# A change to a kernel

A Trainium2 kernel in raw Bass. Each change is traced through the code before it is run; then its result is given, and at the end why.

## The inputs

From the reference program:

~~~python
kernel_name = 'mk_xattn_seq_d4_seqx_r4_c09a52'
~~~

The reference program's inputs, by name, type and shape:

~~~text
x: float32 [8, 112, 256]
ctx_1024: float32 [8, 375, 256]
mask_Bx1xSxS2_ff0: float32 [8, 1, 112, 375]
L0_xattn_sa_ln_g: float32 [256]
L0_xattn_sa_ln_b: float32 [256]
L0_xattn_sa_in_w: float32 [768, 256]
L0_xattn_sa_in_b: float32 [768]
L0_xattn_sa_out_w: float32 [256, 256]
L0_xattn_sa_out_b: float32 [256]
L0_xattn_ca_q_ln_g: float32 [256]
L0_xattn_ca_q_ln_b: float32 [256]
L0_xattn_ca_kv_ln_g: float32 [256]
L0_xattn_ca_kv_ln_b: float32 [256]
L0_xattn_ca_in_w: float32 [768, 256]
L0_xattn_ca_in_b: float32 [768]
L0_xattn_ca_out_w: float32 [256, 256]
L0_xattn_ca_out_b: float32 [256]
L0_xattn_moe_ln_g: float32 [256]
L0_xattn_moe_ln_b: float32 [256]
L0_xattn_router_w: float32 [8, 256]
L0_xattn_router_b: float32 [8]
L0_xattn_e_fc1_w: float32 [8, 1024, 256]
L0_xattn_e_fc1_b: float32 [8, 1024]
L0_xattn_e_fc2_w: float32 [8, 256, 1024]
L0_xattn_e_fc2_b: float32 [8, 256]
L1_xattn_ln1a_g: float32 [256]
L1_xattn_ln1a_b: float32 [256]
L1_xattn_ln1b_g: float32 [256]
L1_xattn_ln1b_b: float32 [256]
L1_xattn_ln2a_g: float32 [256]
L1_xattn_ln2a_b: float32 [256]
L1_xattn_ln2b_g: float32 [256]
L1_xattn_ln2b_b: float32 [256]
L1_xattn_sa_qw: float32 [256, 256]
L1_xattn_sa_qb: float32 [256]
L1_xattn_sa_kw: float32 [256, 256]
L1_xattn_sa_kb: float32 [256]
L1_xattn_sa_vw: float32 [256, 256]
L1_xattn_sa_vb: float32 [256]
L1_xattn_sa_pw: float32 [256, 256]
L1_xattn_sa_pb: float32 [256]
L1_xattn_ca_qw: float32 [256, 256]
L1_xattn_ca_qb: float32 [256]
L1_xattn_ca_kw: float32 [256, 256]
L1_xattn_ca_kb: float32 [256]
L1_xattn_ca_vw: float32 [256, 256]
L1_xattn_ca_vb: float32 [256]
L1_xattn_ca_pw: float32 [256, 256]
L1_xattn_ca_pb: float32 [256]
L1_xattn_m1_w1: float32 [256, 1024]
L1_xattn_m1_b1: float32 [1024]
L1_xattn_m1_w2: float32 [1024, 256]
L1_xattn_m1_b2: float32 [256]
L1_xattn_m2_w1: float32 [256, 1024]
L1_xattn_m2_b1: float32 [1024]
L1_xattn_m2_w2: float32 [1024, 256]
L1_xattn_m2_b2: float32 [256]
L2_xattn_s1: float32 [256]
L2_xattn_wq_c: float32 [256, 16, 64]
L2_xattn_wk_c: float32 [256, 4, 64]
L2_xattn_wv_c: float32 [256, 4, 64]
L2_xattn_wo_c: float32 [1024, 256]
L2_xattn_s2: float32 [256]
L2_xattn_w1_1: float32 [256, 2048]
L2_xattn_w2_1: float32 [1024, 256]
L2_xattn_s3: float32 [256]
L2_xattn_wq_s: float32 [256, 16, 64]
L2_xattn_wk_s: float32 [256, 4, 64]
L2_xattn_wv_s: float32 [256, 4, 64]
L2_xattn_wo_s: float32 [1024, 256]
L2_xattn_s4: float32 [256]
L2_xattn_w1_2: float32 [256, 2048]
L2_xattn_w2_2: float32 [1024, 256]
L3_xattn_ln1_w: float32 [256]
L3_xattn_ln2_w: float32 [256]
L3_xattn_Wq: float32 [256, 1024]
L3_xattn_Wk: float32 [256, 256]
L3_xattn_Wv: float32 [256, 256]
L3_xattn_Wo: float32 [1024, 256]
L3_xattn_Wgate: float32 [256, 1024]
L3_xattn_Wup: float32 [256, 1024]
L3_xattn_Wdown: float32 [1024, 256]
~~~

## The kernel

This version passes the check below. Parts that the changes do not touch are left out, as marked.

~~~python
from contextlib import ExitStack
import numpy as np
import concourse.bass as bass
from concourse import mybir
F32 = mybir.dt.float32
I32 = mybir.dt.int32
ALU = mybir.AluOpType
ACT = mybir.ActivationFunctionType
AX_X = mybir.AxisListType.X
P = 128
B, S, D = 8, 112, 256
T = 375
KC, KP = 3, 125
H, HG = 16, 4
DC = D // P
E, FF = 8, 1024
FC = FF // P
HALF = B // 2 * S
NEG = -1.0e30
class Attn:
    def __init__(self, name, dh, cross, kind, eps, norm_ctx=False, mask=None, qk=None, qkv_bias=False, out_bias=None,
                 reads_ctx=False):
        self.name, self.dh, self.cross, self.kind, self.eps = name, dh, cross, kind, eps
        self.norm_ctx, self.mask, self.qk, self.qkv_bias, self.out_bias = norm_ctx, mask, qk, qkv_bias, out_bias
        self.reads_ctx = reads_ctx
        self.nk = T if cross else S
        self.kp = KP if cross else S
        self.kc = KC if cross else 1
        self.cq = H * dh // P
        self.keys_first = qk == "norm"
        self.heads = 1 if cross and not self.keys_first else HG
        self.units = 4 * self.kc if self.keys_first else H // self.heads
        self.gu = self.units // 4
        self.no = 1 if dh == 16 else 2
        self.wg = 1 if dh == 16 else 2
        self.lag = 3 if cross else 2
        self.nprobs = 4
        self.s_banks = 4 if cross else 2
        self.w_banks = [7] if cross else [7, 2]
        self.out_step = 5 if cross else 3
        if self.keys_first:
            self.lag = 2 if cross else 1
            self.w_banks = [7, 5] if cross else [7, 5, 2, 3]
            self.out_step = 3 if cross else 2
        self.dve, self.pool = {}, {}
        if dh == 16 and cross:
            self.plan = {2: ["XT"], 4: ["CT0"], 6: ["Q0"], 8: ["CT1"], 9: ["Q1"], 11: ["K0"], 12: ["K1"], 13: ["V0"], 14: ["V1"]}
            self.dve = {0: ["norm"], 2: ["cnorm"]} if norm_ctx else {0: ["norm"]}
        elif dh == 16:
            self.plan = {1: ["XT"], 2: ["Q", "K0"], 3: ["V0"]}
            self.dve = {0: ["norm"], 1: ["stats"]} if reads_ctx else {0: ["norm"]}
        elif cross:
            self.plan = {2: ["CT0"], 3: ["CT1"], 4: ["XT"], 6: ["QP0"], 7: ["QP1"], 8: ["KP0"], 9: ["KP1"],
                         10: ["V0"], 11: ["V1"], 12: ["QT0"], 13: ["QT1"], 14: ["KT0"], 15: ["KT1"]}
            if qk == "norm":
                self.plan = {0: ["XT"], 1: ["QP0"], 2: ["QP1", "CT0"], 3: ["CT1"], 4: ["KP0"], 5: ["KP1"], 6: ["V0"], 7: ["V1"],
                             9: ["QT0"], 10: ["QT1"], 11: ["KT0", "KT1"]}
                self.dve = {0: ["norm"], 3: ["qsq"], 4: ["qss"], 5: ["ksq"], 6: ["kss"], 7: ["rsq", "qsc"], 8: ["ksc"]}
            else:
                self.plan = {4: ["XT"], 6: ["QP0"], 7: ["QP1"], 8: ["CT0"], 9: ["CT1"], 10: ["KP0"], 11: ["KP1"],
                             12: ["V0"], 13: ["V1"], 14: ["QT0", "QT1"], 15: ["KT0", "KT1"]}
                self.dve = {0: ["norm"], 2: ["cnorm"],
                            11: ["kr0"], 12: ["kr1"], 13: ["kr2"], 14: ["kr3"]}
                self.pool = {8: ["qr0"], 9: ["qr1"], 10: ["qr2"], 11: ["qr3"], 12: ["qr4"], 13: ["qr5"]}
        else:
            self.plan = {0: ["XT", "QP0", "QP1"], 1: ["KP0", "V0"], 3: ["QT0", "QT1", "KT0", "KT1"]}
            self.dve = {0: ["norm"], 1: ["qsq", "qss", "ksq", "kss", "rsq", "qsc", "ksc"]}
        self.pieces = [x for s in sorted(self.plan) for x in self.plan[s]]
        self.bank_of = {x: i % len(self.w_banks) for i, x in enumerate(self.pieces)}
        self.early = [x for s in sorted(self.plan) if s < self.out_step for x in self.plan[s]]
    def in_bank(self, bank, before=None):
        end = len(self.pieces) if before is None else self.pieces.index(before)
        return sum(self.bank_of[x] == bank for x in self.pieces[:end])
class Mlp:
    def __init__(self, name, kind, eps, act, out_bias=None, experts=1):
        self.name, self.kind, self.eps, self.act, self.out_bias, self.experts = name, kind, eps, act, out_bias, experts
BLOCKS = [
# ... lines 78 to 91 left out
NROWS = 6
class Batch:
    def __init__(self, i, o):
        self.i, self.o = i, o
    def __add__(self, k):
        return Batch(self.i, self.o + k)
def parity(m):
    return (m if isinstance(m, int) else m.o) % 2
def pair(m):
    return m // 2 if isinstance(m, int) else m.i + m.o // 2
def starts():
    at = dict(w=0, w0=0, w1=0, w2=0, w3=0, turn=0, pair=0, out=0, xn=0, cn=0, unit=0, masked=0, group=0, o=0, qk=0, ctx=0, mask=0, ff=0, hh=0, wat=0, wml=0)
    rows = []
    for blk in BLOCKS:
# ... lines 106 to 131 left out
START = starts()
def columns():
    at, n = {}, 0
    def put(name, width):
        nonlocal n
        at[name] = n
        n += width
    for blk in BLOCKS:
# ... lines 140 to 163 left out
COL, NCOL = columns()
def attn_width(blk):
    return DC * blk.cq * P + 2 * DC * D + blk.cq * D
def mlp_width(blk):
    return DC * FF * (1 if blk.act == "gelu" else 2) + FC * D + (FC if blk.experts > 1 else 0)
def build(nc, x, ctx, mask, consts, rows, b2, rbias, attn_w, mlp_w, out):
    with ExitStack() as es:
        def sb(name, shape, dt=F32):
            return es.enter_context(nc.sbuf_tensor(name, shape, dt))
        def sem(name):
            return es.enter_context(nc.semaphore(name))
        X = sb("X", [S, B, D])
# ... lines 176 to 207 left out
        oT = view["oT"].rearrange("p (c s) -> p c s", s=S)
# ... lines 209 to 213 left out
        G = arena[:, 0:FC * B * S].rearrange("p (f n) -> p f n", f=FC)
# ... lines 215 to 238 left out
        ps = es.enter_context(nc.psum_tensor("ps", [P, 8, 512], F32))
        S_BANK, T_BANK, O_BANK, W_BANK = 0, 4, 6, 7
        L_BANK = 4
# ... lines 242 to 251 left out
        w_done = [sem(f"w_done{w}") for w in range(4)]
        out_full, out_done = sem("out_full"), sem("out_done")
# ... lines 254 to 271 left out
        PREV_CROSS = {}
        last = None
        for n, blk in enumerate(BLOCKS):
# ... lines 275 to 277 left out
        ATTN = [n for n, blk in enumerate(BLOCKS) if isinstance(blk, Attn)]
        MLPS = [n for n, blk in enumerate(BLOCKS) if isinstance(blk, Mlp)]
        def wat_at(n):
            return (5 * FF // 2) * (ATTN.index(n) % 2) if BLOCKS[n].dh == 16 else 0
        def attn_weights(n):
            blk, o = BLOCKS[n], wat_at(n)
            dq = blk.cq * P
            wq = wat[:, o:o + DC * dq].rearrange("p (k n) -> p k n", k=DC)
            o += DC * dq
            wk = wat[:, o:o + DC * D].rearrange("p (k n) -> p k n", k=DC)
            o += DC * D
            wv = wat[:, o:o + DC * D].rearrange("p (k n) -> p k n", k=DC)
            o += DC * D
            wo = wat[:, o:o + blk.cq * D].rearrange("p (k n) -> p k n", k=blk.cq)
            return wq, wk, wv, wo
        WH = 4 * FF + FC
        def wml_half(n):
            return MLPS.index(n) % 2 if BLOCKS[n].act == "gelu" else 0
        def mlp_weights(n, half=None):
            blk = BLOCKS[n]
            o = WH * (wml_half(n) if half is None else half)
            w1n = FF * (1 if blk.act == "gelu" else 2)
            w1 = wml[:, o:o + DC * w1n].rearrange("p (k n) -> p k n", k=DC)
            o += DC * w1n
            w2 = wml[:, o:o + FC * D].rearrange("p (f n) -> p f n", f=FC)
            return w1, w2, wml[:, o + FC * D:o + FC * D + FC]
# ... lines 304 to 320 left out
        def head_of(u):
            return 8 * (u // 8) + 2 * (u % 4) + u // 4 % 2
        def batches(eng, body):
            body(0)
            with eng.Fori(0, B // 2 - 1) as i:
                body(Batch(i, 1))
                body(Batch(i, 2))
            body(B - 1)
            body(B)
        def count(base, per, b, k=0):
            if isinstance(b, int):
                return b * per + (base + k)
            return b.i * (2 * per) + max(b.o * per + base + k, 1)
        def more(b):
            return not isinstance(b, int) or b < B - 1
        def lagged(b, s, lag, units):
            b, s = (b, s - lag) if s >= lag else (b + -1, s - lag + units)
            return None if isinstance(b, int) and not 0 <= b < B else (b, s)
        def steps(b, blk, lag):
            return range(lag if isinstance(b, int) and b == B else blk.units)
        def evacuated(blk, st, m, name):
            w = blk.bank_of[name]
            return w_done[w], count(st[f"w{w}"], blk.in_bank(w), m, blk.in_bank(w, name) + 1)
        def wait_evacuated(eng, blk, st, m, names):
            for w in range(len(blk.w_banks)):
                mine = [x for x in names if blk.bank_of[x] == w]
                if mine:
                    eng.wait_ge(*evacuated(blk, st, m, max(mine, key=blk.pieces.index)))
        def wait(eng, s, value):
            if isinstance(value, int) and value <= 0:
                return
            eng.wait_ge(s, value)
        @block.sync
        def _(sp):
            def load_attn(n):
                blk, o = BLOCKS[n], wat_at(n)
                i = ATTN.index(n)
                back = 2 if blk.dh == 16 else 1
                if i >= back:
                    sp.wait_ge(out_done, START[ATTN[i - back] + 1]["out"])
                sp.dma_start(wat[:, o:o + attn_width(blk)], attn_w[n]).then_inc(wat_loaded[i % 2], 16)
            def load_mlp(n):
                blk, half = BLOCKS[n], wml_half(n)
                i = MLPS.index(n)
                if i:
                    sp.wait_ge(out_done, START[MLPS[i - 1] + 1]["out"])
                sp.dma_start(wml[:, WH * half:WH * half + mlp_width(blk)], mlp_w[n]).then_inc(wml_loaded[half], 16)
            def load_context(n):
                blk, st = BLOCKS[n], START[n]
                np_ = len(blk.pieces)
                if PREV_CROSS.get(n) is not None:
                    sp.wait_ge(out_done, START[PREV_CROSS[n] + 1]["out"])
                def load(m, par):
                    sp.dma_start(craw[:, par], ctx[m].rearrange("(k p) d -> p k d", p=KP))\
                        .then_inc(ctx_loaded[par], 16)
                    if blk.mask == "input":
                        sp.dma_start(mask_sb[:, par], mask[m])\
                            .then_inc(mask_loaded[par], 16)
                for m in range(B):
# ... lines 380 to 383 left out
                    elif m >= 2:
                        if blk.norm_ctx:
                            sp.wait_ge(cn_ready, st["cn"] + m - 1)
                        else:
                            sp.wait_ge(w_full, st["w"] + (m - 2) * np_ + blk.pieces.index("CT1") + 1)
                        if blk.mask == "input":
                            sp.wait_ge(masked, st["masked"] + (m - 1) * blk.units)
# ... lines 391 to 402 left out
            for n, blk in enumerate(BLOCKS):
                if n == moe:
                    for e in range(2, E):
                        sp.wait_ge(out_done, START[n]["out"] + B * e)
                        sp.dma_start(wml[:, WH * (e % 2):WH * (e % 2) + mlp_width(blk)], mlp_w[n][e])\
                            .then_inc(wml_loaded[e % 2], 16)
# ... lines 409 to 412 left out
                if isinstance(blk, Attn) and (blk.cross or blk.reads_ctx):
                    load_context(n)
            sp.wait_ge(out_done, START[-1]["out"])
            sp.dma_start(out.rearrange("b s d -> s b d"), X[:, :, :]).then_inc(stored, 16)
            sp.wait_ge(stored, 16)
        NLOAD = 5 * 16
        @block.tensor
        def _(pe):
            def attention(n):
                blk, st = BLOCKS[n], START[n]
                np_, units, gu, lag = len(blk.pieces), blk.units, blk.gu, blk.lag
                wq, wk, wv, wo = attn_weights(n)
                mm = nc.tensor.matmul
                def piece(m, name, outs_before):
                    par, half = parity(m), pair(m)
                    W_BANK = blk.w_banks[blk.bank_of[name]]
                    done, value = evacuated(blk, st, m, name)
                    wait(pe, done, value - 1)
                    if outs_before is not None and blk.bank_of[name] == 0:
                        wait(pe, out_done, outs_before)
                    source = {"Q": ["XT"], "K": ["CT0", "CT1"] if blk.cross else ["XT"]}
                    source["V"] = source["K"]
                    if name[1:] != "T0" and name[1:] != "T1":
                        wait_evacuated(pe, blk, st, m, [x for x in source.get(name[0], []) if blk.bank_of[x] != blk.bank_of[name]])
                    if name == "XT":
                        pe.wait_ge(xn_ready, count(st["xn"], 1, m, 1))
                        for c in range(DC):
                            last = nc.tensor.transpose(ps[:, W_BANK, c * S:(c + 1) * S], xn[:, c * P:(c + 1) * P],
                                                       ident[0:S, 0:S])
                    elif name in ("CT0", "CT1"):
                        c = int(name[2])
                        if blk.norm_ctx:
                            pe.wait_ge(cn_ready, count(st["cn"], 1, m, 1))
                        else:
                            pe.wait_ge(ctx_loaded[par], half * 16 + (st["ctx"] * 16 + 16))
                        for q in range(KC):
                            src = cn[0:KP, q] if blk.norm_ctx else craw[:, par, q]
# ... lines 450 to 491 left out
                def scores(b, s):
                    free = masked if blk.mask else exped
                    base = st["masked"] if blk.mask else st["unit"]
                    wait(pe, free, count(base, units, b, s - blk.s_banks + 1))
                    if s == 0:
                        wait_evacuated(pe, blk, st, b, [x for x in blk.pieces if x in ("Q", "Q0", "Q1", "K0", "K1", "QT0", "QT1", "KT0", "KT1")])
                    if blk.keys_first:
                        g, q = divmod(s, blk.kc)
# ... lines 500 to 508 left out
                def turn(b, s):
                    pe.wait_ge(scaled, count(st["turn"], units, b, s + 1))
                    wait(pe, turned, count(st["turn"], units, b, s - 1))
                    buf = probs[0:S, s % blk.nprobs]
                    for i in range(blk.heads):
                        for q in range(blk.kc):
                            o = (i * blk.kc + q) * S
                            last = nc.tensor.transpose(ps[0:blk.kp, T_BANK + s % 2, o:o + S],
                                                       buf[:, i * blk.nk + q * blk.kp:i * blk.nk + (q + 1) * blk.kp],
                                                       ident[0:S, 0:S])
                    last.then_inc(transposed, 1)
                def weigh(b, g):
                    if not blk.keys_first:
                        pe.wait_ge(turned, count(st["turn"], units, b, (g + 1) * gu))
                    elif blk.kc > 1:
                        pe.wait_ge(summed, count(0, 4, b, g + 1))
# ... lines 525 to 527 left out
                    if g == blk.wg - 1:
                        wait(pe, o_done, count(st["o"], blk.no, b))
                        wait_evacuated(pe, blk, st, b, [x for x in blk.pieces if x[0] == "V"])
                    if g == 3 and blk.no == 2:
# ... lines 532 to 534 left out
                        if blk.dh == 16:
                            for i in range(HG):
                                c = g // 2
                                last = mm(ps[32 * i:32 * i + 32, O_BANK, c * S:(c + 1) * S], vz16[0:kp, par, q, head_of(g * HG + i)],
                                          pT[0:kp, g % 4, q, i], start=g % 2 == 0 and q == 0,
                                          stop=g % 2 == 1 and q == blk.kc - 1, skip_group_check=True)
                        else:
                            for z in range(2):
                                last = mm(ps[64 * z:64 * z + 64, O_BANK, 0:HG * S], vz64[0:kp, par, q, (g - 1 + z) * 64:(g + z) * 64],
                                          pT[0:kp, (g - 1 + z) % 4, q], start=q == 0, stop=q == blk.kc - 1, skip_group_check=True)
                    if blk.keys_first:
                        for z in range(2):
                            sums = psums[0:kp, g - 1 + z] if blk.kc > 1 else pT[0:kp, g - 1 + z, 0]
                            last = mm(ps[64 * z:64 * z + 64, L_BANK, 0:HG * S], ones[0:kp], sums, start=True, stop=True,
                                      skip_group_check=True)
                    last.then_inc(av_done, 1)
                def project(b, prep):
                    pe.wait_ge(o_done, count(st["o"], blk.no, b, blk.no))
                    k = sum(blk.bank_of[x] == 0 for x in blk.early) if more(prep + -1) else 0
                    wait(pe, w_done[0], count(st["w0"], blk.in_bank(0), prep, k))
                    for c in range(blk.cq):
                        last = mm(ps[0:S, W_BANK, 0:D], oT[:, c], wo[:, c], start=c == 0, stop=c == blk.cq - 1)
                    last.then_inc(out_full, 1)
                pe.wait_ge(wat_loaded[st["wat"] % 2], 16 * (st["wat"] // 2 + 1))
                for name in blk.pieces:
                    piece(0, name, None)
                def body(b):
                    for s in steps(b, blk, blk.out_step + 1):
                        if b != B:
                            scores(b, s)
                        at = lagged(b, s, lag, units)
                        if at and not blk.keys_first:
                            turn(*at)
                        at = lagged(b, s, lag + 1 - blk.keys_first, units)
                        if blk.keys_first and s == blk.out_step and b != 0:
                            project(b + -1, min(b + 1, B) if isinstance(b, int) else b + 1)
                        if at and at[1] % (gu * blk.wg) == gu * blk.wg - 1:
                            weigh(at[0], at[1] // gu)
                        if not blk.keys_first and s == blk.out_step and b != 0:
                            project(b + -1, min(b + 1, B) if isinstance(b, int) else b + 1)
# ... lines 575 to 578 left out
            def feed_forward(n):
# ... lines 580 to 590 left out
                if blk.experts > 1:
# ... lines 592 to 603 left out
                    for b in range(B):
                        if b >= 2:
                            pe.wait_ge(out_done, st["out"] + b - 1)
                        mm(ps[0:S, T_BANK + b % 2, 0:D], gT[:, b * S:(b + 1) * S], b2_sb[:, :], start=True, stop=True)\
                            .then_inc(out_full, 1)
                def expert(base_f, base_o, w1, w2, e_wait):
                    e_wait()
                    nb = 4
                    for half in range(2):
                        for f in range(FC):
# ... lines 614 to 623 left out
                            else:
                                wait(pe, f_done, base_f + (t - 1))
                                for v in range(2):
                                    for k2 in range(DC):
# ... lines 628 to 632 left out
                    for b in range(B):
                        if b % 4 == 0:
                            pe.wait_ge(f_done, base_f + FC * (b // 4 + 1))
                        if b >= 2:
                            pe.wait_ge(out_done, base_o + (b - 1))
                        else:
                            pe.wait_ge(out_done, base_o)
                        for f in range(FC):
                            last = mm(ps[0:S, T_BANK + b % 2, 0:D], G[:, f, b * S:(b + 1) * S], w2[:, f],
# ... lines 642 to 656 left out
            for n, blk in enumerate(BLOCKS):
                wait(pe, out_done, START[n]["out"])
                (attention if isinstance(blk, Attn) else feed_forward)(n)
        @block.scalar
        def _(act):
            go = nc.scalar.activation
            def attention(n):
# ... lines 664 to 666 left out
                def piece(m, name):
                    par, k = parity(m), blk.pieces.index(name)
                    if name in ("Q", "Q0", "Q1"):
                        return
                    act.wait_ge(w_full, count(st["w"], np_, m, k + 1))
                    W = ps[:, blk.w_banks[blk.bank_of[name]]]
                    if name == "XT":
                        for c in range(DC):
                            bias = cs(blk.name + "_b", DC)[:, c:c + 1] if blk.kind == "ln" else 0.0
                            last = go(hT[:, c], W[:, c * S:(c + 1) * S], ACT.Identity, bias=bias,
                                      scale=cs(blk.name + "_g", DC)[:, c:c + 1])
                    elif name in ("CT0", "CT1"):
                        c = int(name[2])
                        if blk.norm_ctx:
                            bias = cs(blk.name + "_cb", DC)[:, c:c + 1] if blk.kind == "ln" else 0.0
                            last = go(cT[:, c], W[:, 0:T], ACT.Identity, bias=bias, scale=cs(blk.name + "_cg", DC)[:, c:c + 1])
                        else:
                            last = go(cT[:, c], W[:, 0:T], ACT.Copy)
                    elif name in ("K0", "K1"):
                        for i, c in enumerate([int(name[1])] if blk.cross else range(DC)):
                            last = go(kT[:, par, c, 0:nk], W[:, i * S:i * S + nk], ACT.Identity,
                                      bias=cs(blk.name + "_bk", DC)[:, c:c + 1])
                    elif name in ("V0", "V1"):
                        chunks = ([0, 1] if name == "V0" else [2]) if blk.cross else [0]
                        for i, q in enumerate(chunks):
                            src = W[0:kp, i * D:(i + 1) * D]
                            if blk.dh == 16:
                                dst = vz[0:kp, par, q * H * 32:(q + 1) * H * 32]
                                dst = bass.AP(tensor=dst.tensor, offset=dst.offset, ap=[list(dst.ap[0]), [64, 8], [48, 2], [1, 16]])
                                last = go(dst, src.rearrange("p (a z d) -> p a z d", z=2, d=16), ACT.Copy)
                            else:
                                last = go(vz64[0:kp, par, q], src, ACT.Copy)
                    elif name in ("QP0", "QP1"):
                        i = int(name[2])
                        last = go(qt[0:S, i * 512:(i + 1) * 512], W[0:S], ACT.Copy)
                    elif name in ("KP0", "KP1"):
                        chunks = ([0, 1] if name == "KP0" else [2]) if blk.cross else [0]
                        last = go(kt[0:kp, chunks[0]:chunks[-1] + 1], W[0:kp, 0:len(chunks) * D].rearrange("p (k d) -> p k d", d=D),
                                  ACT.Copy)
                    elif name in ("QT0", "QT1"):
                        i = int(name[2])
                        for z in range(2):
                            last = go(qz[:, par, 8 * i + 4 * z:8 * i + 4 * z + 4], W[:, 0:4 * S].rearrange("p (r s) -> p r s", s=S),
                                      ACT.Identity, scale=cs("mask64", 2)[:, z:z + 1])
                    elif name in ("KT0", "KT1"):
                        c = int(name[2])
                        last = go(kT[:, par, c, 0:nk], W[:, 0:nk], ACT.Copy)
                    last.then_inc(w_done[blk.bank_of[name]], 1)
                def exps(b, s):
                    if blk.keys_first:
                        act.wait_ge(scored, count(st["unit"], units, b, s + 1))
                        g, q = divmod(s, blk.kc)
                        wait(act, av_done, count(st["group"], 2, b, g // 2 - 1))
                        go(pT[0:kp, g, q], ps[0:kp, S_BANK + s % blk.s_banks, 0:HG * S].rearrange("p (h s) -> p h s", s=S), ACT.Exp)\
                            .then_inc(exped, 1)
                        return
                    act.wait_ge(maxed, count(st["turn"], units, b, s + 1))
                    wait(act, transposed, count(st["turn"], units, b, s - blk.nprobs + 1))
                    src = ms[0:S, s % 2] if blk.mask else ps[0:S, S_BANK + s % blk.s_banks]
                    for i in range(blk.heads):
# ... lines 727 to 730 left out
                def evacuate(b, o):
                    act.wait_ge(av_done, count(st["group"], 4 // blk.wg, b, 4 if blk.no == 1 else o + 1))
                    if blk.dh == 16:
                        for c in range(DC):
                            last = go(oT[:, c], ps[:, O_BANK, c * S:(c + 1) * S], ACT.Identity,
                                      bias=cs(blk.name + "_bv", DC)[:, c:c + 1])
                    else:
                        last = go(oT[:, 4 * o:4 * o + 4], ps[:, O_BANK, 0:4 * S].rearrange("p (r s) -> p r s", s=S), ACT.Copy)
                    last.then_inc(o_done, 1)
# ... lines 740 to 806 left out
        def _(dve):
# ... lines 808 to 810 left out
                def __init__(self, base):
                    self.base, self.k = base, 0
                def __call__(self, ins):
                    self.k += 1
                    ins.then_inc(step, 1)
                    dve.wait_ge(step, self.base + self.k)
            def rsqrt(link, dst, p, n):
                a, y, t = var[0:p, 0:n], dst[0:p, 0:n], newton[0:p, 0:n]
                link(v.tensor_scalar(y.bitcast(I32), a.bitcast(I32), 1, None, ALU.logical_shift_right))
                link(v.tensor_scalar(y.bitcast(I32), y.bitcast(I32), -1.0, float(0x5F3759DF), ALU.mult, ALU.add))
                for _ in range(3):
                    link(v.tensor_tensor(t, y, y, ALU.mult))
                    link(v.scalar_tensor_tensor(t, t, -0.5, a, ALU.mult, ALU.mult))
                    link(v.scalar_tensor_tensor(y, t, 1.5, y, ALU.add, ALU.mult))
# ... lines 825 to 842 left out
            def normalise(dst, src, kind, scale, mean):
                if kind == "rms":
                    return v.tensor_scalar(dst, src, scale, None, ALU.mult)
                return v.tensor_scalar(dst, src, mean, scale, ALU.subtract, ALU.mult)
# ... lines 847 to 859 left out
            def attention(n):
# ... lines 861 to 864 left out
                def xs(m):
                    return X[:, m] if isinstance(m, int) else X[:, bass.ds(m.i * 2 + m.o, 1)].rearrange("p o d -> p (o d)")
                def extra(name, m, link):
# ... lines 868 to 874 left out
                    elif name == "norm":
                        if not isinstance(m, int) or m > 0:
                            dve.wait_ge(w_full, count(st["w"], np_, m, blk.pieces.index("XT") + 1 - np_))
                        one = slice(m, m + 1) if isinstance(m, int) else bass.ds(m.i * 2 + m.o, 1)
                        mean = mv8[0:S, one, 0:1].rearrange("p b o -> p (b o)")
                        normalise(xn[:, :], xs(m), blk.kind, rstd8[:, one], mean).then_inc(xn_ready, 1)
                    elif name == "cnorm":
                        dve.wait_ge(ctx_loaded[par], half * 16 + (st["ctx"] * 16 + 16))
                        if not isinstance(m, int) or m > 0:
                            dve.wait_ge(w_full, count(st["w"], np_, m, blk.pieces.index("CT1") + 1 - np_))
                        for q in range(KC):
                            mq = slice(KC * m + q, KC * m + q + 1) if isinstance(m, int) else bass.ds(m.i * (2 * KC) + (m.o * KC + q), 1)
                            last = normalise(cn[0:KP, q], craw[:, par, q], blk.kind, ctx_rstd[blk.kind][:, mq], ctx_mean[:, mq])
                        last.then_inc(cn_ready, 1)
                    elif name == "qsq":
                        dve.wait_ge(*evacuated(blk, st, m, "QP1"))
                        link(v.tensor_tensor(sq[0:S], qt[0:S], qt[0:S], ALU.mult))
                    elif name == "qss":
# ... lines 893 to 912 left out
                    elif name in ("kr0", "kr1", "kr2", "kr3"):
                        k4 = kt[0:KP].rearrange("p k (h d) -> p k h d", d=64)
                        s4 = sq[0:KP, 0:KC * D].rearrange("p (k h d) -> p k h d", k=KC, d=64)
                        for q in range(KC):
                            cos = cs("cosk", KC * 64, KP)[:, q * 64:(q + 1) * 64].unsqueeze(1)
                            sin = cs("sink", KC * 64, KP)[:, q * 64:(q + 1) * 64].unsqueeze(1)
                            if name == "kr0":
                                if q == 0:
                                    dve.wait_ge(*evacuated(blk, st, m, "KP1"))
                                last = v.tensor_tensor(s4[:, q, :, 0:32], k4[:, q, :, 32:64], sin[:, :, 0:32].broadcast_to([KP, 4, 32]), ALU.mult)
                            elif name == "kr1":
# ... lines 924 to 931 left out
                def piece(m, name):
                    if name not in ("Q", "Q0", "Q1"):
                        return
                    par, k = parity(m), blk.pieces.index(name)
                    dve.wait_ge(w_full, count(st["w"], np_, m, k + 1))
                    m16 = cs("mask16", 8).unsqueeze(2).broadcast_to([P, 8, S])
                    for i, c in enumerate(range(DC) if name == "Q" else [int(name[1])]):
                        W = ps[:, blk.w_banks[blk.bank_of[name]], i * S:(i + 1) * S]
                        last = v.scalar_tensor_tensor(qz[:, par, 8 * c:8 * c + 8], W.unsqueeze(1).broadcast_to([P, 8, S]),
                                                      cs(blk.name + "_bq", DC)[:, c:c + 1], m16, ALU.add, ALU.mult)
                    last.then_inc(w_done[blk.bank_of[name]], 1)
                def maxima(b, s):
                    par, half = parity(b), pair(b)
                    dve.wait_ge(scored, count(st["unit"], units, b, s + 1))
                    src = ps[0:S, S_BANK + s % blk.s_banks, 0:blk.heads * nk].rearrange("p (h k) -> p h k", k=nk)
                    if blk.mask:
                        wait(dve, exped, count(st["unit"], units, b, s - 1))
                        if blk.mask == "input":
                            if s == 0:
# ... lines 951 to 959 left out
                def reciprocals(b, s):
                    dve.wait_ge(exped, count(st["unit"], units, b, s + 1))
                    us = slice(s * blk.heads, (s + 1) * blk.heads)
                    v.reciprocal(rinv[:, us], rowsum[:, us]).then_inc(recipd, 1)
                def copy_turned(b, s):
                    dve.wait_ge(transposed, count(st["turn"], units, b, s + 1))
                    g = s // gu
                    wait(dve, av_done, count(st["group"], 4 // blk.wg, b, g - 3 if blk.wg == 1 else g // 2 - 1))
                    T_ = ps[0:kp, T_BANK + s % 2]
                    if blk.cross:
                        last = v.tensor_copy(pT[0:kp, g % 4, :, s % HG], T_[:, 0:KC * S].rearrange("p (k s) -> p k s", s=S))
                    else:
                        last = v.tensor_copy(pT[0:kp, g % 4, 0], T_[:, 0:HG * S].rearrange("p (h s) -> p h s", s=S))
                    last.then_inc(turned, 1)
                def add_chunks(b, s):
                    g, q = divmod(s, blk.kc)
                    if q == 0:
                        return
                    dve.wait_ge(exped, count(st["unit"], units, b, s + 1))
                    new = pT[0:kp, g, q].rearrange("p h s -> p (h s)")
                    if q == 1:
                        v.tensor_tensor(psums[0:kp, g], pT[0:kp, g, 0].rearrange("p h s -> p (h s)"), new, ALU.add)\
                            .then_inc(part_summed, 1)
                    else:
                        dve.wait_ge(part_summed, count(0, 4, b, g + 1))
                        v.tensor_tensor(psums[0:kp, g], psums[0:kp, g], new, ALU.add).then_inc(summed, 1)
                def divide(b, p):
                    dve.wait_ge(av_done, count(st["group"], 2, b, p + 1))
                    v.reciprocal(inverse, ps[:, L_BANK, 0:HG * S]).then_inc(inverted, 1)
                    dve.wait_ge(inverted, count(st["pair"], 2, b, p + 1))
                    v.tensor_tensor(oT[:, 4 * p:4 * p + 4], ps[:, O_BANK, 0:HG * S].rearrange("p (r s) -> p r s", s=S),
                                    inverse.rearrange("p (r s) -> p r s", s=S), ALU.mult).then_inc(o_done, 1)
                def update(b):
                    dve.wait_ge(out_full, count(st["out"], 1, b, 1))
                    W = ps[0:S, W_BANK, 0:D]
                    if blk.out_bias is not None:
                        links[0](v.tensor_tensor(xo[:, 0], W, bias_rows[0:S, blk.out_bias], ALU.add))
                        v.tensor_tensor(xs(b), xo[:, 0], xs(b), ALU.add).then_inc(out_done, 1)
                    else:
                        v.tensor_tensor(xs(b), W, xs(b), ALU.add).then_inc(out_done, 1)
                link = Links(chain[0])
                statistics(link, blk)
                start = chain[0] + link.k
                link = Links(start)
                for s in range(units):
                    for name in blk.dve.get(s, []):
                        extra(name, 0, link)
                    for name in blk.plan.get(s, []):
                        piece(0, name)
                c0 = link.k
                cu = int(blk.out_bias is not None)
                context = Links(start + B * c0 + (B - 2) * cu)
                def body(b):
# ... lines 1013 to 1016 left out
                    else:
                        link = Links(count(start + c0 - cu, c0 + cu, b))
                    links[0] = link
                    if blk.reads_ctx and b == B - 1:
                        dve.wait_ge(ctx_read, B)
                        context_statistics(context)
                        link = links[0] = Links(context.base + context.k)
                    for s in steps(b, blk, blk.out_step + 1):
                        if b != B and not blk.keys_first:
                            maxima(b, s)
                        at = lagged(b, s, 1, units)
                        if at and not blk.keys_first:
                            reciprocals(*at)
                        elif at and blk.kc > 1:
                            add_chunks(*at)
                        at = lagged(b, s, lag, units)
                        if at and not blk.keys_first:
                            copy_turned(*at)
                        elif at and at[1] % (2 * gu) == 2 * gu - 1:
                            divide(at[0], at[1] // (2 * gu))
                        if s == blk.out_step and b != 0:
                            update(b + -1)
                        if more(b):
                            for name in blk.dve.get(s, []):
                                extra(name, b + 1, link)
                            for name in blk.plan.get(s, []):
                                piece(b + 1, name)
                    if b == B:
                        chain[0] = start + B * (c0 + cu) + context.k
                batches(dve, body)
            def feed_forward(n):
                blk, st = BLOCKS[n], START[n]
                link = Links(chain[0])
                statistics(link, blk)
                for b in range(B):
                    last = normalise(xnA[:, b], X[:, b], blk.kind, rstd8[:, b:b + 1], mv8[0:S, b, 0:1])
                last.then_inc(xn_ready, 1)
                if blk.experts > 1:
                    dve.wait_ge(gate_full, 1)
                    link(v.tensor_tensor(logits, ps[0:S, T_BANK, 0:B * E].rearrange("p (b e) -> p b e", b=B),
                                         rb_row[0:S].rearrange("p (b e) -> p b e", b=B), ALU.add))
                    link(v.tensor_reduce(lmax, logits, AX_X, ALU.max))
                    v.tensor_tensor(rank, logits, lmax.unsqueeze(2).broadcast_to([S, B, E]), ALU.subtract).then_inc(gate_exp, 1)
                    dve.wait_ge(gate_exp, 2)
                    for b in range(B):
                        lj = logits[:, b].unsqueeze(1).broadcast_to([S, E, E])
# ... lines 1063 to 1075 left out
                    for b in range(B):
                        dve.wait_ge(out_full, st["out"] + b + 1)
                        v.tensor_tensor(X[:, b], ps[0:S, T_BANK + b % 2, 0:D], X[:, b], ALU.add).then_inc(out_done, 1)
                    chain[0] += link.k
                    base = chain[0]
                    with dve.Fori(0, E // 2) as i:
                        l2 = Links(i * 1 + base)
                        dve.wait_ge(out_done, i * (2 * B) + (st["out"] + B))
                        l2(v.tensor_copy(gcur, gates[:, bass.ds(2 * i, 2)]))
                        for half in range(2):
                            for b in range(B):
                                dve.wait_ge(out_full, i * (2 * B) + (st["out"] + B + half * B + b + 1))
                                v.scalar_tensor_tensor(X[:, b], ps[0:S, T_BANK + b % 2, 0:D], gcur[:, half, b:b + 1], X[:, b],
                                                       ALU.mult, ALU.add).then_inc(out_done, 1)
                    chain[0] += E // 2
                    return
                if blk.act != "gelu":
                    ba, bf = GLU_BASE[n]
                    for t in range(2 * FC):
# ... lines 1095 to 1098 left out
                        if blk.act == "swiglu":
                            v.tensor_scalar(ta[:, t % 2], g_ps, 7.0, None, ALU.min).then_inc(fu_read, 1)
                            link(v.tensor_scalar(tc[:, t % 2], u_ps, -7.0, 7.0, ALU.max, ALU.min))
                            dve.wait_ge(fu_read, bf + t + 1)
# ... lines 1103 to 1108 left out
                for b in range(B):
                    dve.wait_ge(out_full, st["out"] + b + 1)
                    W = ps[0:S, T_BANK + b % 2, 0:D]
                    if blk.out_bias is not None:
                        link(v.tensor_tensor(xo[:, b % 2], W, bias_rows[0:S, blk.out_bias], ALU.add))
                        v.tensor_tensor(X[:, b], xo[:, b % 2], X[:, b], ALU.add).then_inc(out_done, 1)
                    else:
                        v.tensor_tensor(X[:, b], W, X[:, b], ALU.add).then_inc(out_done, 1)
                chain[0] += link.k
            v.memset(var[:, :], 1.0).then_inc(step, 1)
# ... lines 1119 to 1121 left out
            for n, blk in enumerate(BLOCKS):
                wait(dve, out_done, START[n]["out"])
                (attention if isinstance(blk, Attn) else feed_forward)(n)
        @block.gpsimd
        def _(pool):
            pool.memset(ones[:, :], 1.0)
            pool.memset(vz[:, :, :], 0.0).then_inc(zeroed, 1)
            def attention(n):
# ... lines 1130 to 1133 left out
                def rotate(name, m):
# ... lines 1135 to 1137 left out
                    if k == 0:
                        pool.wait_ge(*evacuated(blk, st, m, "QP1"))
                    if k < 2:
                        d, o = slice(32 * k, 32 * k + 32), slice(32 - 32 * k, 64 - 32 * k)
# ... lines 1142 to 1156 left out
                def scale(b, s):
                    pool.wait_ge(recipd, count(st["turn"], units, b, s + 1))
                    p3 = probs[0:S, s % blk.nprobs, 0:blk.heads * nk].rearrange("p (h k) -> p h k", k=nk)
                    r3 = rinv[:, s * blk.heads:(s + 1) * blk.heads].unsqueeze(2).broadcast_to([S, blk.heads, nk])
                    pool.tensor_tensor(p3, p3, r3, ALU.mult).then_inc(scaled, 1)
# ... lines 1162 to 1164 left out
                def body(b):
                    for s in steps(b, blk, 0):
                        if more(b):
                            for name in blk.pool.get(s, []):
                                rotate(name, b + 1)
                        scale(b, s)
# ... lines 1171 to 1173 left out
            for n, blk in enumerate(BLOCKS):
                if isinstance(blk, Attn):
                    wait(pool, out_done, START[n]["out"])
                    attention(n)
def pack_columns(a):
    return a.reshape(-1, P).T
def chunked(w):
    k = w.shape[0] // P
    return w.reshape(k, P, -1).transpose(1, 0, 2).reshape(P, -1)
def kernel(**inputs):
# ... lines 1184 to 1200 left out
    for blk, pre in (("L0_sa", "sa"), ("L0_ca", "ca")):
# ... lines 1202 to 1205 left out
    def put(name, block_):
        consts[:block_.shape[0], COL[name]:COL[name] + block_.shape[1]] = block_
# ... lines 1208 to 1222 left out
    put("earlier", np.tile((np.arange(E)[None] < np.arange(E)[:, None]).astype(np.float32).reshape(1, -1), (P, 1)))
    put("rw", chunked(np.ascontiguousarray(a[L0 + "router_w"].T)))
    arrays = {
        "x": a["x"], "ctx": a["ctx_1024"], "mask": a["mask_Bx1xSxS2_ff0"].reshape(B, S, T), "consts": consts,
        "rows": np.stack([a[L0 + "sa_out_b"], a[L0 + "ca_out_b"], a[L1 + "sa_pb"], a[L1 + "m1_b2"], a[L1 + "ca_pb"], a[L1 + "m2_b2"]]),
        "b2": a[L0 + "e_fc2_b"], "rbias": np.tile(a[L0 + "router_b"], B),
    }
    def attn(name, wq, wk, wv, wo):
        arrays["wa_" + name] = np.ascontiguousarray(np.concatenate([chunked(w) for w in (wq, wk, wv, wo)], 1))
    def mlp(name, w1, w2):
        arrays["wm_" + name] = np.ascontiguousarray(np.concatenate([chunked(w1), chunked(w2)], 1))
# ... lines 1234 to 1249 left out
    for name, arr in arrays.items():
        arr = np.ascontiguousarray(arr)
        feeds["in_" + name] = arr
        ap[name] = nc.dram_tensor("in_" + name, arr.shape, mybir.dt.from_np(arr.dtype), kind="ExternalInput").ap()
    out = nc.dram_tensor("out_x", (B, S, D), F32, kind="ExternalOutput").ap()
# ... lines 1255 to 1260 left out
~~~

## The check

Each version is built for the chip and then run in the instruction-level simulator with its race detector on. The run must end, and the outputs must be finite and agree with the reference within bounds. A version can fail by a data race, a semaphore race, a deadlock, NaN or inf, wrong values, a read of memory that it has not written, or a refusal by the build. The simulator fills memory that was never written with NaN and refuses most reads of bytes that still belong to an earlier tile.

## Change 1, to the kernel above

~~~diff
--- before.py
+++ after.py
@@ -40,8 +40,9 @@
         self.out_step = 5 if cross else 3
         if self.keys_first:
             self.lag = 2 if cross else 1
-            self.w_banks = [7, 5] if cross else [7, 5, 2, 3]
+            self.w_banks = [7, 5] if cross else [7, 5, 2]
             self.out_step = 3 if cross else 2
+        self.out_bank = 7 if cross else 3
         self.dve, self.pool = {}, {}
         if dh == 16 and cross:
             self.plan = {2: ["XT"], 4: ["CT0"], 6: ["Q0"], 8: ["CT1"], 9: ["Q1"], 11: ["K0"], 12: ["K1"], 13: ["V0"], 14: ["V1"]}
@@ -53,9 +54,9 @@
             self.plan = {2: ["CT0"], 3: ["CT1"], 4: ["XT"], 6: ["QP0"], 7: ["QP1"], 8: ["KP0"], 9: ["KP1"],
                          10: ["V0"], 11: ["V1"], 12: ["QT0"], 13: ["QT1"], 14: ["KT0"], 15: ["KT1"]}
             if qk == "norm":
-                self.plan = {0: ["XT"], 1: ["QP0"], 2: ["QP1", "CT0"], 3: ["CT1"], 4: ["KP0"], 5: ["KP1"], 6: ["V0"], 7: ["V1"],
-                             9: ["QT0"], 10: ["QT1"], 11: ["KT0", "KT1"]}
-                self.dve = {0: ["norm"], 3: ["qsq"], 4: ["qss"], 5: ["ksq"], 6: ["kss"], 7: ["rsq", "qsc"], 8: ["ksc"]}
+                self.plan = {0: ["CT0", "CT1"], 1: ["XT", "KP0"], 2: ["KP1"], 3: ["QP0"], 4: ["QP1"], 5: ["V0"], 6: ["V1"],
+                             8: ["QT0"], 9: ["QT1"], 10: ["KT0"], 11: ["KT1"]}
+                self.dve = {0: ["norm"], 3: ["ksq"], 4: ["kss"], 5: ["qsq"], 6: ["qss", "rsq"], 7: ["qsc", "ksc"]}
             else:
                 self.plan = {4: ["XT"], 6: ["QP0"], 7: ["QP1"], 8: ["CT0"], 9: ["CT1"], 10: ["KP0"], 11: ["KP1"],
                              12: ["V0"], 13: ["V1"], 14: ["QT0", "QT1"], 15: ["KT0", "KT1"]}
@@ -428,7 +429,7 @@
                     W_BANK = blk.w_banks[blk.bank_of[name]]
                     done, value = evacuated(blk, st, m, name)
                     wait(pe, done, value - 1)
-                    if outs_before is not None and blk.bank_of[name] == 0:
+                    if outs_before is not None and blk.w_banks[blk.bank_of[name]] == blk.out_bank:
                         wait(pe, out_done, outs_before)
                     source = {"Q": ["XT"], "K": ["CT0", "CT1"] if blk.cross else ["XT"]}
                     source["V"] = source["K"]
@@ -550,10 +551,11 @@
                     last.then_inc(av_done, 1)
                 def project(b, prep):
                     pe.wait_ge(o_done, count(st["o"], blk.no, b, blk.no))
-                    k = sum(blk.bank_of[x] == 0 for x in blk.early) if more(prep + -1) else 0
-                    wait(pe, w_done[0], count(st["w0"], blk.in_bank(0), prep, k))
+                    if blk.out_bank in blk.w_banks:
+                        k = sum(blk.bank_of[x] == 0 for x in blk.early) if more(prep + -1) else 0
+                        wait(pe, w_done[0], count(st["w0"], blk.in_bank(0), prep, k))
                     for c in range(blk.cq):
-                        last = mm(ps[0:S, W_BANK, 0:D], oT[:, c], wo[:, c], start=c == 0, stop=c == blk.cq - 1)
+                        last = mm(ps[0:S, blk.out_bank, 0:D], oT[:, c], wo[:, c], start=c == 0, stop=c == blk.cq - 1)
                     last.then_inc(out_full, 1)
                 pe.wait_ge(wat_loaded[st["wat"] % 2], 16 * (st["wat"] // 2 + 1))
                 for name in blk.pieces:
@@ -991,7 +993,7 @@
                                     inverse.rearrange("p (r s) -> p r s", s=S), ALU.mult).then_inc(o_done, 1)
                 def update(b):
                     dve.wait_ge(out_full, count(st["out"], 1, b, 1))
-                    W = ps[0:S, W_BANK, 0:D]
+                    W = ps[0:S, blk.out_bank, 0:D]
                     if blk.out_bias is not None:
                         links[0](v.tensor_tensor(xo[:, 0], W, bias_rows[0:S, blk.out_bias], ALU.add))
                         v.tensor_tensor(xs(b), xo[:, 0], xs(b), ALU.add).then_inc(out_done, 1)
@@ -1032,8 +1034,6 @@
                         at = lagged(b, s, lag, units)
                         if at and not blk.keys_first:
                             copy_turned(*at)
-                        elif at and at[1] % (2 * gu) == 2 * gu - 1:
-                            divide(at[0], at[1] // (2 * gu))
                         if s == blk.out_step and b != 0:
                             update(b + -1)
                         if more(b):
@@ -1041,6 +1041,8 @@
                                 extra(name, b + 1, link)
                             for name in blk.plan.get(s, []):
                                 piece(b + 1, name)
+                        if at and blk.keys_first and at[1] % (2 * gu) == 2 * gu - 1:
+                            divide(at[0], at[1] // (2 * gu))
                     if b == B:
                         chain[0] = start + B * (c0 + cu) + context.k
                 batches(dve, body)
~~~

### Trace

1. The diff, hunk by hunk.
   - Hunk 1: keys-first self attention has `w_banks` [7, 5, 2] instead of four. `out_bank` is 7 for cross and 3 for every self block.
   - Hunk 2: cross qk-norm `plan` and `dve` are reordered, context and keys first.
   - Hunk 3: a piece waits `out_done` only if its bank is `out_bank`.
   - Hunk 4: `project` waits `w_done[0]` only if `out_bank` is in `w_banks`, and writes `ps[0:S, blk.out_bank, 0:D]`.
   - Hunk 5: `update` reads that bank.
   - Hunks 6 and 7: `divide` moves after `update`, the extras and the pieces of its step.

2. Is bank 3 free in self blocks? Scores use `S_BANK + s % 2`, so banks 0 and 1. T_BANK uses 4 and 5 (dh 16), L_BANK is 4, O_BANK is 6. Pieces use 7, 2 or 7, 5, 2. Bank 3 belongs to `project` alone. The output is 256 fp32, 1 KiB, inside one bank, and the operands keep their kind. At block borders, `wait(pe, out_done, START[n]["out"])` holds the next cross block's scores off bank 3 until every update has read it.

3. With bank 3, `project` has lost the `w_done[0]` wait and, in the keys-first self block, the indirect `out_done` wait. Can project(b) overwrite the bank while update(b-1) reads it? It keeps `pe.wait_ge(o_done, count(st["o"], blk.no, b, blk.no))`.
   - Keys-first self: units 4, lag 1, `gu` 1, `out_step` 2. update(b-1) is in DVE body b at s=2. divide(b,1) has s-1 = 3, so it is in body b+1 at s=0, later. The Trainium skill states that the VectorE queue is strict FIFO and that increments on an engine instruction fire on completion. divide also waits its own reciprocal's `inverted`. Full `o_done` for b therefore follows update(b-1).
   - dh 16 self: units 4, lag 2, `out_step` 3. update(b-1) is in body b at s=3; copy_turned(b,3) is in body b+1 at s=1. weigh(b,3) waits `turned` to 4(b+1), evacuate waits its `av_done`, and project waits evacuate's `o_done`. The chain holds.
   - Trips: b=0 has nothing before it. For b=7, divide(7,1) or copy_turned(7,3) is in body 8, and update(6) is in body 7.

4. Does three-bank rotation keep sources safe? The self pieces are XT(7), QP0(5), QP1(2), KP0(7), V0(5), QT0(2), QT1(7), KT0(5), KT1(2). QP0, QP1 and V0 wait for XT through `wait_evacuated`. KP0 shares XT's bank, and `wait(pe, done, value - 1)` requires one evacuation there, which is XT. Each bank gets 3 pieces per batch. `evacuated` derives its counts from `in_bank`; the update of START's w0 to w3 is in left-out lines of starts, so it is not judged.

5. Cross rotation: CT0(7), CT1(5), XT(7), KP0(5), KP1(7), QP0(5), QP1(7), V0(5), V1(7), QT0(5), QT1(7), KT0(5), KT1(7). Seven and six pieces.
   - KP0 waits CT0 explicitly, and `value - 1` = 1 on bank 5 is CT1.
   - KP1 waits CT1 explicitly; its own bank's value 2 covers CT0 and XT.
   - QP0 waits XT. QP1 has value 3 on its bank, which includes XT.
   - V0 waits CT0 and has CT1 behind it on bank 5; V1 is the mirror.

6. Cross `project` in bank 7: `out_step` 3 makes `early` CT0, CT1, XT, KP0, KP1, so k = 3 (CT0, XT, KP1). In body b at s=3 these are issued and must be evacuated. The next bank-7 piece is QP1 at s=4, and the new test 7 == 7 keeps its `out_done` wait. The argument value passed in is in left-out lines of body. Before body b's project, body b-1's later pieces QP1, V1, QT1 and KT1 lie after project(b-2), so CT0 cannot pass its update by omission of the test.

7. The end of cross: body 7 has no pieces, so does project(7) race update(6)? divide(7,1) has s-2 = 11 and falls in body 8 at s=1; update(6) is in body 7 at s=3. `o_done` closes it.

8. Buffers under the new plan.
   - `craw`: load m waits `(m - 2) * np_ + index("CT1") + 1`, now 13(m-2)+2, exactly CT0 and CT1 of m-2. Those are its readers, as the CT branch without norm_ctx shows.
   - `cT`: CT0(b+1) is evacuated after its `w_full`, and on PE it follows V1(b). The Trainium skill has MATMULs completing in program order.
   - `xn`: norm(b+1) waits XT(b) by index, now 3-13 relative; XT(b+1) waits `xn_ready`, produced at s=0.
   - `kt`, `qt`: KP0(b+1) and QP0(b+1) come after all the transposes of b.
   - `vz64`: V0(b+1) at s=5 writes the parity that weigh(b-1,3) reads. That weigh is at s=1 of body b, earlier on PE. In self it is at s=0 and V0 at s=1. Closed.

9. The norm extras: ksq at 3, kss 4, qsq 5, qss and rsq 6, qsc and ksc 7. qsq waits `evacuated(..., "QP1")`, issued at s=4. Both sums precede rsq, and qsc still precedes ksc. QT0 is at 8 and KT0 at 10. Does swapping the `sq` users break it? Each pair writes and reduces before the next writes, and qsq goes through `link`, which waits its own increment. The bodies of qss, ksq, kss, rsq, qsc and ksc are left out of extra, as are the QT and KT waits of piece. The number of extras is unchanged, so `c0` is plausibly unchanged.

10. Moved `divide`: can a cycle appear?
   - Self s=0: DVE does norm(b+1), which needs XT(b) long past, then divide(b-1,1). PE does scores(b,0), weigh(b-1,3), then XT(b+1). No cycle.
   - Self s=1: extras wait QP1 and KP evacuations; PE's s=1 pieces need only XT and ACT work. exps(b,0) and exps(b,1) need `av_done` 2b-1, already given.
   - Self s=2: PE does project(b-1), then weigh(b,1), which waits `o_done` 2b from divide(b-1,1) at s=0. DVE does update(b-1), then divide(b,0). The orders agree.
   - Cross s=1: divide(b-1,1) has no extras before it; project at s=3 comes later. Cross s=7: qsc and ksc precede divide(b,0), and neither depends on weigh(b,1).
   - Would `oT[:, 0:4]` be overwritten under project(b-1)? divide(b,0) waits weigh(b,1)'s `av_done`, and project precedes that weigh on PE.

11. `psums[0]`: add_chunks in body b+1 at s=2 follows divide(b,0) in body b at s=7, which waited for the weigh that reads it. `psums[2]` is rewritten from s=8, after divide(b-1,1) at s=1. Nothing opens here.

12. Could the two CT pieces at s=0 stall? Load b+1 needs CT1(b-1), issued a body earlier; in the prologue nothing with m below 2 waits for CT1. KT0(b) and KT1(b) are evacuated before scores(b,0), which waits for both, so banks 5 and 7 are clear.

13. Weighing: every printed hazard closes. The riskiest new access is project's write to bank 3 without an `out_done` wait, closed by the `o_done` wait, whose producer follows update(b-1). The remainder is risk in the left-out norm extras and body calls. The forecast is a pass.

Verdict before the run: it passes the check (chance of passing: 86 in 100).

### Result

The version passed the check.

## Why change 1 passed

A near version deadlocked:

~~~text
DeadlockException: Deadlock detected!
simulate(): machine quiescent with 16 timeline(s) still parked — deadlock:
  Core 0: PE waits for DVE, DVE waits for PE.
  The program has branches, so an instruction said to be still to come may never run.
  Core 0: PE is stuck at I-380 (Matmult, kernel.py:560): out_done (Sem117) is 0 and must be >= 1. DVE I-9113 (TensorTensor, kernel.py:1001) would add 1, but comes 3 instructions after I-9109, where DVE is stuck; 91 more instructions would add to it.
[cut]
~~~

From that version to this one:

~~~diff
--- before.py
+++ after.py
@@ -555,6 +555,4 @@
                         k = sum(blk.bank_of[x] == 0 for x in blk.early) if more(prep + -1) else 0
                         wait(pe, w_done[0], count(st["w0"], blk.in_bank(0), prep, k))
-                    else:
-                        wait(pe, out_done, count(st["out"], 1, b))
                     for c in range(blk.cq):
                         last = mm(ps[0:S, blk.out_bank, 0:D], oT[:, c], wo[:, c], start=c == 0, stop=c == blk.cq - 1)
~~~

The easiest place to break is `project` in self blocks. It now writes bank 3 with no `w_done[0]` or `out_done` wait, so it could overwrite a bank that `update` of the previous batch still reads. The surviving line `pe.wait_ge(o_done, count(st["o"], blk.no, b, blk.no))` keeps it right. In keys-first blocks the last `o_done` of batch b comes from `divide(b, 1)`, in body b+1 at s=0, behind `update(b-1)` in body b at s=2 on the same DVE queue. For dh 16 it comes through `turned`, `av_done` and `evacuate`, also behind that update.

The near version added `wait(pe, out_done, count(st["out"], 1, b))`. Body 1 runs as `Batch(0, 1)`, so `project` gets `Batch(0, 0)`. `count` then returns `b.i * (2 * per) + max(b.o * per + base + k, 1)` = 0 + max(0, 1) = 1 where the base is 0, although no earlier output exists. The message agrees: the PE Matmult I-380 needs `out_done` at 1 and finds 0. The increment is on I-9113 in `update`, three instructions after I-9109, where DVE is stuck, likely on `out_full`, which this projection must raise. The deciding rule, the clamp to at least 1, comes from the code. The claim that bank 3 stays ordered uses the skill page's in-order VectorE queue.

On a chip. No chip run of this version is shown, and a pass in the simulator leaves that open.

The trace in hindsight. The forecast was right. Step 3 decided it: the `o_done` chain orders `project(b)` behind `update(b-1)` for both kinds of self block, with b=0 and b=7 traced. One detail of step 12 is wrong: pieces of batch m are issued in body m-1, so CT1(b-1) is issued in body b-2, two bodies before CT1(b+1), not one. That gives the load more room, so the conclusion of the step stands. The pass settles, for the simulator, the doubts left in step 9 (bodies of the norm extras, link counts), step 4 (the w0 to w3 bases in `starts`) and step 6 (the value passed as `outs_before`), all of which rested on left-out lines. The trace did not meet the clamp in `count`, which the passing version need not face in `project`'s `out_done` wait because that wait is absent.

To carry over. When a projection moves to its own PSUM bank and its release wait is dropped or added, trace whether a kept wait already follows the previous read, and evaluate any added count at the first looped batch, where a clamp to 1 can demand the projection's own result.
